# A change to a kernel

A Trainium2 kernel in raw Bass. Each change is traced through the code before it is run; then its result is given, and at the end why.

## The inputs

From the reference program:

~~~python
kernel_name = 'mk_macaron_d2_jaxref_r8_5c6e75'
~~~

The reference program's inputs, by name, type and shape:

~~~text
L0_attn_x: float32 [8, 512, 128]
L0_attn_A: float32 [32, 32]
L0_attn_Bm: float32 [32, 32]
L0_attn_C: float32 [128, 32]
L0_attn_D: float32 [128]
L0_attn_W_in: float32 [32, 128]
L0_attn_b_in: float32 [32]
L0_ffn_gate_w: float32 [8, 128]
L0_ffn_w1: float32 [8, 128, 512]
L0_ffn_b1: float32 [8, 512]
L0_ffn_w2: float32 [8, 512, 128]
L0_ffn_b2: float32 [8, 128]
L1_attn_w_qkv: float32 [128, 384]
L1_attn_w_out: float32 [128, 128]
L1_ffn_ln_gamma: float32 [128]
L1_ffn_ln_beta: float32 [128]
L1_ffn_mu: float32 [128, 16, 16]
L1_ffn_scale: float32 [1]
L1_ffn_w1: float32 [16, 128, 32]
L1_ffn_b1: float32 [16, 32]
L1_ffn_w2: float32 [16, 32, 128]
L1_ffn_b2: float32 [16, 128]
~~~

## The kernel

This version passes the check below. Parts that the changes do not touch are left out, as marked.

~~~python
from contextlib import ExitStack
import concourse.bass as bass
import numpy as np
from concourse import mybir
F32 = mybir.dt.float32
BF16 = mybir.dt.bfloat16
I32 = mybir.dt.int32
ALU = mybir.AluOpType
ACT = mybir.ActivationFunctionType
AX = mybir.AxisListType
P = 128
B, S, D = 8, 512, 128
T = B * S // P
TB = S // P
# ... lines 15 to 23 left out
H, DH = 16, 8
# ... lines 25 to 35 left out
R_COS, R_SIN, R_MQ, R_MK, R_ALL = 0, S, 2 * S, 2 * S + P, 2 * S + 2 * P
# ... lines 37 to 48 left out
def rotary_constants():
    c = np.zeros((P, R_ALL), np.float32)
    inv_freq = (1.0 / np.float32(10000.0) ** (np.arange(0, DH, 2, dtype=np.float32) / DH)).astype(np.float32)
    freqs = np.arange(S, dtype=np.float32)[None, :] * inv_freq[:, None]
    dim = (np.arange(P) // (H // 2)) % DH % (DH // 2)
    c[:, R_COS:R_COS + S] = np.cos(freqs)[dim]
    upper = (np.arange(P) // (H // 2)) % DH >= DH // 2
    c[:, R_SIN:R_SIN + S] = np.sin(freqs)[dim] * np.where(upper, 1, -1)[:, None]
# ... lines 57 to 62 left out
def peeled(engine, start, stop, body):
    body(start)
    with engine.Fori(start + 1, stop) as i:
        body(i)
class Chain:
    def __init__(self, engine, sem, n=0):
        self.engine, self.sem, self.n = engine, sem, n
# ... lines 70 to 77 left out
def build(nc, a, consts, rotary, out, xhat_dram, yrow_dram, stages="fsf"):
    ctx = ExitStack()
    with ctx:
# ... lines 81 to 97 left out
        xT = sb("xT", [P, 2, S])
        arena = sb("arena", [P, 2 * B * S])
# ... lines 100 to 182 left out
        cos, sin = rot[:, R_COS:R_COS + S], rot[:, R_SIN:R_SIN + S]
# ... lines 184 to 189 left out
        q_stack = [carve(arena, 4096 * i, (H, S), BF16) for i in range(2)]
        k_stack = [carve(arena2, 4096 * i, (H, S), BF16) for i in range(2)]
        prob_e = [carve(arena3, TB * E_LEN * i, (TB, E_LEN)) for i in range(2)]
        v_aug = [carve(arena4, 2048 * i, (TB, H, 32)) for i in range(2)]
        o_t = [carve(arena4, 4096 + 2048 * i, (TB, S)) for i in range(2)]
        raw = sb("raw", [P, 2, S])
        swapped = carve(arena2, 8192, (2, S))
        cut = sb("cut", [P, 2, 3, S], BF16)
        neg_m = sb("neg_m", [P, 2, TB, H])
        m_left = sb("m_left", [P, TB, DH])
        m_cut = sb("m_cut", [P, 2, TB, 3, H // 2], BF16)
        m_rows = carve(arena2, 10240, (2, S), BF16)[0:3 * H // 2]
        o_den = sb("o_den", [P, H])
        o_tok = carve(arena2, 9216, (TB, D))
        o_hd = arena2[:, 9728:9728 + S]
# ... lines 205 to 275 left out
        def setup_vector(dve, chain):
# ... lines 277 to 284 left out
            for w, n in ((0, 32), (1, 8)) if "f" in stages else ():
                v, left = bsplit[:, w, 0, 0:n], bsplit[:, w, 1, 0:n]
                part = [bparts[:, w, r, 0:n] for r in range(3)]
                chain(nc.vector.tensor_copy(part[0], v))
                chain(nc.vector.tensor_tensor(left, v, part[0], ALU.subtract))
                chain(nc.vector.tensor_copy(part[1], left))
                chain(nc.vector.tensor_tensor(part[2], left, part[1], ALU.subtract))
            dve.sem_inc(bias_cut, 1)
        def scan_setup_scalar(act):
# ... lines 294 to 302 left out
            act.sem_inc(placed_w, 1)
            for l in range(1, LEVELS):
# ... lines 305 to 307 left out
                act.sem_inc(pow_kept, 1)
# ... lines 309 to 328 left out
        def slots_unit_first(dve):
            dve.wait_ge(mixw_in, MIXW)
            nc.vector.tensor_tensor(mu_t[:, 0], mu[:], mu[:], ALU.mult).then_inc(mix_set[0], 1)
# ... lines 332 to 338 left out
        def slots_unit_last(dve, chain):
# ... lines 340 to 342 left out
            nc.vector.tensor_tensor(mu[:], mu[:], mu_t[:, 1], ALU.mult).then_inc(mix_set[3], 1)
# ... lines 344 to 350 left out
        def stats_take(dve, n, g):
            if n == len(stages) or ("take", n, g) in taken:
                return
            taken.add(("take", n, g))
# ... lines 355 to 364 left out
            nc.vector.tensor_tensor(st[:, 2, c], me, mo, ALU.add)
            nc.vector.tensor_tensor(st[:, 3, c], me, mo, ALU.subtract)
            stats_chain(nc.vector.tensor_tensor(st[:, 4, c], m2e, m2o, ALU.add))
            nc.vector.tensor_scalar(mean[:, c], st[:, 2, c], 0.5, None, ALU.mult)
            stats_chain(nc.vector.scalar_tensor_tensor(st[:, 5, c], st[:, 3, c], float(P // 4), st[:, 3, c], ALU.mult, ALU.mult))
            stats_chain(nc.vector.tensor_tensor(st[:, 6, c], st[:, 4, c], st[:, 5, c], ALU.add))
            scale, shift = ((1.0 + EPS) / P, EPS * EPS) if stages[n] == "m" else (1.0 / P, EPS)
            nc.vector.tensor_scalar(st[:, 7, c], st[:, 6, c], scale, shift, ALU.mult, ALU.add).then_inc(var_sem, 1)
        def stats_root(act, n, g):
            if n == len(stages) or ("root", n, g) in taken:
                return
            taken.add(("root", n, g))
# ... lines 377 to 379 left out
        def stats_finish(dve, n, g):
            if n == len(stages) or ("finish", n, g) in taken:
                return
            taken.add(("finish", n, g))
# ... lines 384 to 386 left out
            nc.vector.scalar_tensor_tensor(shift_by[:, c], mean[:, c], -1.0, rstd[:, c], ALU.mult, ALU.mult).then_inc(ready_sem, 1)
# ... lines 388 to 422 left out
        def ffn(n):
# ... lines 424 to 440 left out
            def vector(dve):
# ... lines 442 to 445 left out
                over_e = lambda v: v.unsqueeze(1).to_broadcast([P, E, T])
                over_t = lambda v: v.unsqueeze(2).to_broadcast([P, E, T])
                top, esum, prob, first, dest, lane, row = (r_t[:, k, :] for k in range(7))
                em = cst[:, C_EM:C_EM + E * T].rearrange("p (e t) -> p e t", e=E)
                chain(nc.vector.tensor_reduce(top, by_token(r_log[:]), AX.X, ALU.max))
                nc.vector.tensor_tensor(r_exp[:], r_log[:], over_e(top), ALU.subtract).then_inc(s["log_ready"], 1)
                chain(nc.vector.tensor_tensor(r_eq[:], r_log[:], over_e(top), ALU.is_equal))
                chain(nc.vector.tensor_tensor(r_scan[:], r_eq[:], em, ALU.mult))
# ... lines 454 to 457 left out
                chain(nc.vector.tensor_reduce(esum, by_token(r_log[:]), AX.X, ALU.add))
                chain(nc.vector.reciprocal(prob, esum))
                chain(nc.vector.tensor_scalar(prob, prob, 0.5, None, ALU.mult))
# ... lines 461 to 465 left out
                nc.vector.tensor_tensor_scan(flat(r_scan[:]), one, flat(r_tot[:]), 0.0, ALU.mult, ALU.add)
                chain(nc.vector.tensor_reduce(cnt, r_tot[:], AX.X, ALU.add))
                chain(nc.vector.tensor_scalar(r_ei[:, 0, :], cnt, float(P - 1), None, ALU.add))
                chain(nc.vector.tensor_scalar(r_ei[:, 1, :], r_ei[:, 0, :], 7, None, ALU.logical_shift_right))
                chain(nc.vector.tensor_copy(tiles, r_ei[:, 1, :]))
                nc.vector.tensor_tensor_scan(tiles_to, one[:, 0:E], tiles, 0.0, ALU.mult, ALU.add)
                chain(nc.vector.tensor_tensor_scan(cnt_to, one[:, 0:E], cnt, 0.0, ALU.mult, ALU.add))
                nc.vector.tensor_tensor(r_a, tiles_to, tiles, ALU.subtract)
                chain(nc.vector.tensor_tensor(r_b, cnt_to, cnt, ALU.subtract))
                chain(nc.vector.scalar_tensor_tensor(off, r_a, float(P), r_b, ALU.mult, ALU.subtract))
                chain(nc.vector.tensor_tensor(r_scan[:], r_scan[:], r_tot[:], ALU.subtract))
                chain(nc.vector.tensor_tensor(r_scan[:], r_scan[:], over_t(off), ALU.add))
                chain(nc.vector.tensor_tensor(flat(r_scan[:]), flat(r_scan[:]), bank[3][:, 0:256], ALU.add))
                chain(nc.vector.tensor_tensor(r_scan[:], r_scan[:], r_one[:], ALU.mult))
                chain(nc.vector.tensor_reduce(dest, by_token(r_scan[:]), AX.X, ALU.add))
# ... lines 481 to 489 left out
                ramp = cst[:, C_TILE:C_TILE + ROWS].unsqueeze(1).to_broadcast([P, T, ROWS])
                tcol = cst[:, C_TCOL:C_TCOL + T].unsqueeze(2).to_broadcast([P, T, ROWS])
                chain(nc.vector.tensor_tensor(tile_hot[:, 2], ramp, row.unsqueeze(2).to_broadcast([P, T, ROWS]), ALU.is_equal))
                nc.vector.tensor_tensor(tile_hot[:, 0], tile_hot[:, 2], tcol, ALU.mult)
                nc.vector.tensor_scalar(tile_hot[:, 1], tile_hot[:, 2], cst[:, C_P1:C_P1 + 1], None, ALU.mult).then_inc(s["hot_ready"], 1)
                ends = r_e[0:1, 2, :].unsqueeze(1).to_broadcast([1, ROWS, E])
                tile_no = cst[0:1, C_TILE:C_TILE + ROWS].unsqueeze(2).to_broadcast([1, ROWS, E])
                chain(nc.vector.tensor_tensor(expert_cmp[:], ends, tile_no, ALU.is_le))
                chain(nc.vector.tensor_reduce(expert_f[:], expert_cmp[:], AX.X, ALU.add))
# ... lines 499 to 502 left out
                chain(nc.vector.scalar_tensor_tensor(token, inv[:, 0:ROWS], float(P), inv[:, ROWS:], ALU.mult, ALU.add))
                chain(nc.vector.tensor_scalar(pad, token, 0.0, float(NOWHERE), ALU.is_equal, ALU.mult))
                nc.vector.tensor_scalar(gather_row[:], token, -1.0, 0.0, ALU.add, ALU.max)
                nc.vector.scalar_tensor_tensor(scatter_row[:], token, -1.0, pad, ALU.add, ALU.add).then_inc(s["rows_ready"], 1)
# ... lines 507 to 527 left out
                for g in range(GROUPS):
                    dve.wait_ge(back[g], at["back"][g] + 16)
                    for t in range(GT * g, GT * g + GT):
                        nc.vector.scalar_tensor_tensor(x[:, t, :], yback[:, t, :], prob[:, t:t + 1], x[:, t, :],
                                                       ALU.mult, ALU.add).then_inc(x_done[n + 1], 1)
# ... lines 533 to 647 left out
        def scan(n):
            s = {k: sem(f"s{n}_{k}") for k in (
                "v normed turned xT_ready u_mm u_kept ub_mm level_mm level_done d_added y_mm").split()}
            at = dict.fromkeys(s, 0)
            def vector(dve):
# ... lines 653 to 656 left out
                for l in range(LEVELS):
                    for g in range(2):
                        dve.wait_ge(s["level_mm"], 2 * l + g + 1)
                        dve.wait_ge(s["level_done"], 2 * l + g + 1)
                        nc.vector.tensor_tensor(half(state, g), half(state, g), bank[6 + g][:], ALU.add).then_inc(s["level_done"], 1)
                for b in range(B):
# ... lines 663 to 665 left out
                    nc.vector.tensor_tensor(tiles, tiles, bank[4 + b % 4][:], ALU.add).then_inc(x_done[n + 1], TB)
# ... lines 667 to 670 left out
            def gpsimd(pool):
                pool.wait_ge(scanw_in, 16 * (2 + 3 * NJ))
                with pool.Fori(0, B) as b:
                    pool.wait_ge(s["normed"], TB * b + TB)
                    tiles = x[:, bass.ds(TB * b, TB), :]
                    pool.tensor_tensor(tiles, tiles, d_rep[:].unsqueeze(1).to_broadcast([P, TB, D]), ALU.add).then_inc(s["d_added"], 1)
# ... lines 677 to 727 left out
        def mix(n):
            s, at = mix_sems, {k: v * stages[:n].count("m") for k, v in MIX_COUNTS.items()}
            def centre_vector(dve, g):
                dve.wait_ge(ready_sem, GROUPS * n + g + 1)
                for t in range(GT * g + BY_ACT, GT * g + GT):
                    nc.vector.tensor_scalar(xn[:, t, :], x[:, t, :], mean[:, t:t + 1], rstd[:, t:t + 1],
                                            ALU.subtract, ALU.mult).then_inc(s["centered_v"], 1)
            after_finish[n] = centre_vector
            def vector(dve):
# ... lines 737 to 740 left out
                for b in range(B):
                    dve.wait_ge(s["scaled"], at["scaled"] + b + 1)
                    tiles = xn[:, TB * b:TB * b + TB, :]
                    nc.vector.tensor_tensor(tiles, tiles, beta[:].unsqueeze(1).to_broadcast([P, TB, D]), ALU.add).then_inc(s["xn"], 1)
                norm, unit = st[:, 3, :], st[:, 4, :]
                for half in range(2):
# ... lines 747 to 750 left out
                    nc.vector.tensor_scalar(unit[:, c], unit[:, c], mscale[:, 0:1], None, ALU.mult).then_inc(s["unit_ready"], 1)
# ... lines 752 to 767 left out
                def keep_in(b):
                    dve.wait_ge(s["in_mm"], at["in_mm"] + b + 1)
                    dve.wait_ge(s["weights"], at["weights"] + b + 1)
                    for j in range(2):
                        nc.vector.tensor_scalar(slot_in[:, j, :], bank[1][:, j * D:j * D + D], inv_d[:, bass.ds(b, 1), j:j + 1], None,
                                                ALU.mult).then_inc(s["in_kept"], 1)
# ... lines 774 to 789 left out
                chain(nc.vector.tensor_scalar(inv_c[:], inv_c[:], 0.5, None, ALU.mult))
                chains["m"] = chain.n
                for h in range(2):
                    for j in range(2):
                        dve.wait_ge(s["out_mm"], at["out_mm"] + 2 * h + j + 1)
                        nc.vector.tensor_tensor(slot_out[:, h, 4 * j:4 * j + 4, :], bank[2 + 2 * h + j][:].rearrange("p (b d) -> p b d", b=4),
                                                mb2[:, h, :].unsqueeze(1).to_broadcast([P, 4, D]), ALU.add).then_inc(s["out_kept"], 1)
                for b in range(B):
                    dve.wait_ge(s["y_mm"], at["y_mm"] + b + 1)
                    for k in range(TB):
                        t = TB * b + k
                        nc.vector.scalar_tensor_tensor(x[:, t, :], bank[Y_BANK[b % 4]][:, k * D:k * D + D], inv_c[:, t:t + 1], x[:, t, :],
                                                       ALU.mult, ALU.add).then_inc(x_done[n + 1], 1)
# ... lines 803 to 805 left out
            def gpsimd(pool):
                pool.wait_ge(mixw_in, MIXW)
                for b in range(B):
# ... lines 809 to 814 left out
                    pool.tensor_tensor(tiles, tiles, gamma[:].unsqueeze(1).to_broadcast([P, TB, D]), ALU.mult).then_inc(s["scaled"], 1)
                def units(b):
# ... lines 817 to 821 left out
                    pool.tensor_tensor(xh[:, TB * h:TB * h + TB, :], xn[:, tiles, :], st[:, 4, tiles].unsqueeze(2).to_broadcast([P, TB, D]),
                                       ALU.mult).then_inc(s["unit"], 1)
# ... lines 824 to 935 left out
                    for m in range(2):
                        pe.wait_ge(s[f"kept_c{m}"], at[f"kept_c{m}"] + b + 1)
                        for k in range(2):
                            for j in range(2):
                                c = SLOTS * k + P * j
                                last = pe.transpose(bank[6 + m][:, c:c + P], disp_s[:, h, j, (2 * m + k) * P:(2 * m + k + 1) * P], ident)
                        last.then_inc(s[f"turn_d{m}"], 1)
                def slots_in(b, h):
                    for m in range(2):
                        pe.wait_ge(s[f"kept_d{m}"], at[f"kept_d{m}"] + b + 1)
                    for j in range(2):
                        for k in range(TB):
                            last = pe.matmul(bank[1][:, j * D:j * D + D], disp[:, h, k, j * P:j * P + P], xn[:, bass.ds(TB * b + k, 1), :],
                                             start=(k == 0), stop=(k == TB - 1))
                    last.then_inc(s["in_mm"], 1)
                def turn_slots(b):
                    pe.wait_ge(s["in_kept"], at["in_kept"] + 2 * b + 2)
                    if later(b):
                        pe.wait_ge(s["slotT"], at["slotT"] + b)
                    for j in range(2):
                        last = pe.transpose(bank[1][:, SLOTS + j * P:SLOTS + j * P + P], slot_in[:, j, :], ident)
                    last.then_inc(s["in_turned"], 1)
                def step(b, h):
                    turn_tokens(b + 1, 1 - h)
                    if later(b):
                        turn_slots(b - 1)
                    turn_c(b, h)
                    logits_c(b + 1, 1 - h)
                    turn_d(b, h)
                    logits_d(b + 1, 1 - h)
                    slots_in(b, h)
                turn_tokens(0, 0)
                logits_c(0, 0)
                logits_d(0, 0)
                step(0, 0)
                step(1, 1)
                step(2, 0)
                with pe.Fori(1, 3) as i:
                    step(2 * i + 1, 1)
                    step(2 * i + 2, 0)
                turn_slots(6)
                turn_c(7, 1)
                turn_d(7, 1)
                slots_in(7, 1)
                turn_slots(7)
                pe.wait_ge(s["slotT"], at["slotT"] + B)
                pe.wait_ge(mixw_in, MIXW)
                for g in range(MG):
                    if g >= 2:
                        pe.wait_ge(s["h_gelu"], at["h_gelu"] + MG * (g - 1))
                    for q in range(MG):
                        last = pe.matmul(bank[g % 2][MH * q:MH * q + MH, 0:P], mw1[:, MG * g + q, :],
                                         slotT[:, MG * g + q].rearrange("p b s -> p (b s)"), start=True, stop=True)
                    last.then_inc(s["h_mm"], 1)
                for h in range(2):
                    pe.wait_ge(s["h_gelu"], at["h_gelu"] + MG * (2 * h + 2))
                    for j in range(2):
                        for b in range(4 * j, 4 * j + 4):
                            for g in (2 * h, 2 * h + 1):
                                r = 64 * (g % 2)
                                last = pe.matmul(bank[2 + 2 * h + j][r:r + 64, (b % 4) * D:(b % 4) * D + D],
                                                 hid_diag[:, g, b].rearrange("p q s -> p (q s)"), mw2[:, g, :], start=True, stop=True)
                        last.then_inc(s["out_mm"], 1)
                pe.wait_ge(s["out_kept"], at["out_kept"] + 4)
                for b in range(B):
                    if b >= 4:
                        pe.wait_ge(x_done[n + 1], TB * (b - 3))
                    for k in range(TB):
                        for j in range(2):
                            last = pe.matmul(bank[Y_BANK[b % 4]][:, k * D:k * D + D], combT[:, j, b, k * P:k * P + P], slot_out[:, j, b, :],
                                             start=(j == 0), stop=(j == 1))
                    last.then_inc(s["y_mm"], 1)
            return dict(sync=lambda sp: None, vector=vector, scalar=scalar, tensor=tensor, gpsimd=gpsimd)
# ... lines 1009 to 1021 stand in the diff
            def active(i, step):
                if not isinstance(i, int):
                    return True
                lo, hi = RANGE[step if step in RANGE else step[0]]
                return lo <= i <= hi
            before = {}
            count = 0
            for i in range(-1, B + 2):
                before[i] = count
                count += sum(active(i, step) for _, step in STEPS)
            def uses_before(i):
                return before[i] if isinstance(i, int) else before[2] + len(STEPS) * (i - 2)
            def odd_jobs(i, hh):
                base = uses_before(i)
                for k, (slot, step) in enumerate(st for st in STEPS if active(i, st[1])):
                    if slot == hh:
                        yield step, base + k
            def maxing(i):
                return not isinstance(i, int) or 0 <= i < B
            def exping(i):
                return not isinstance(i, int) or 1 <= i <= B
            SUM_BLOCKS = {1: (0,), 2: (1,), 3: (2, 3)}
            def groups(i, hh):
                if hh % 4:
                    g = hh // 4 - 1
                    b = i - 1
                    if g < 0:
                        g, b = 3, i - 2
                    if not isinstance(i, int) or 0 <= b < B:
                        yield b, g, 4 * b + g
            MAX_UNITS = ((0, (3,)), (1, (2, 0)), (2, (1,)))
            UNITS = {}
            for hh in range(H):
                UNITS[hh] = [("a", hh, hh + hh // 2)]
                if hh % 2:
                    UNITS[hh].append(("b", hh, hh + hh // 2 + 1))
            N_UNITS = H + H // 2
            def turns(engine, body):
                for i in (-1, 0, 1):
                    body(i, i % 2)
                with engine.Fori(1, 3) as r:
                    for par in range(2):
                        body(2 * r + par, par)
                for i in range(6, B + 2):
                    body(i, i % 2)
            def tensor(pe):
                pe.wait_ge(att_w, 1)
                def step_(i, par, step, m):
                    nxt = 1 - par
                    to = bank[7]
                    if m is not None and not (isinstance(m, int) and m == 0):
                        pe.wait_ge(s["misc_read"], m)
                    if step == "xt":
                        for k in range(TB):
                            pe.wait_ge(s["normed"], TB * (i + 1) + k + 1)
                            last = pe.transpose(to[:, k * P:k * P + P], xh[:, 4 * nxt + k, :], ident)
                    elif step[0] == "p":
                        last = pe.matmul(to[:], wqk[:, int(step[1]), :], xT[:, nxt, :], start=True, stop=True)
                    elif step == "v":
                        for k in range(TB):
                            last = pe.matmul(to[:, k * P:k * P + P], xT[:, par, k * P:k * P + P], wqkv[:, 2 * D:], start=True, stop=True)
                    elif step[0] == "m":
                        half = int(step[1])
                        pe.wait_ge(s["m_cut"], 2 * i + 1 if half == 0 else 2 * i)
                        for k in range(TB):
                            last = pe.transpose(to[0:3 * HALF, :].bitcast(BF16)[:, k * P:k * P + P],
                                                m_cut[:, half, k].rearrange("p c h -> p (c h)"), ident_bf[:])
                    elif step[0] == "n":
                        pe.wait_ge(s["sums_read"], TB * (i - 1))
                        k = int(step[1])
                        for g in range(TB):
                            last = pe.transpose(to[:, g * P:g * P + P], o_t[par][:, g, k * P:k * P + P], ident)
                    elif step == "to":
                        for k in range(TB):
                            last = pe.transpose(to[:, k * P:k * P + P], o_tok[:, k, :], ident)
                    elif step == "wo":
                        for k in range(TB):
                            last = pe.matmul(to[:, k * P:k * P + P], o_hd[:, k * P:k * P + P], wout[:], start=True, stop=True)
                    last.then_inc(s["misc_mm"], 1)
                def maxima(i, par, hh, unit, blocks):
                    half = hh // HALF
                    if hh % HALF == 0 and unit == 0:
                        pe.wait_ge(stack_in[half], 16 * 2 * len(Q_PART) * (i + 1))
                    number = 3 * (H * i + hh) + unit
                    to = bank[number % 2 if isinstance(i, int) else (3 * hh + unit) % 2]
                    if not (isinstance(i, int) and number < 2):
                        pe.wait_ge(s["max_read"], number - 1)
                    for col, k in zip((0, 3 * P), blocks):
                        n_keys = (k + 1) * P
                        pe.matmul(to[:, col:col + n_keys], q_stack[par][0:STACK, hh, k * P:k * P + P], k_stack[par][0:STACK, hh, 0:n_keys],
                                  start=True, stop=False)
                        last = pe.matmul(to[:, col + k * P:col + n_keys], ident_bf[:], mask_q[:], start=False, stop=True)
                    last.then_inc(s["max_mm"], 1)
                def exponents(i, par, hh, which):
                    prev = 1 - par
                    rows = STACK + 3
                    if hh % HALF == 0:
                        pe.wait_ge(m_in[hh // HALF], 16 * i)
                    for kind, h, u in UNITS[hh][which:which + 1]:
                        number = N_UNITS * (i - 1) + u
                        b0 = 2 + 2 * (u % 2)
                        if not (isinstance(i, int) and number < 2):
                            pe.wait_ge(s["prob"], number - 1)
                        for head, k, to in (((h, 0, bank[b0][:]), (h, 1, bank[b0 + 1][:, 0:3 * P]), (h, 3, bank[b0 + 1][:, 3 * P:])) if kind == "a"
                                            else ((h - 1, 2, bank[b0][:, 0:2 * P]), (h, 2, bank[b0][:, 2 * P:]))):
                            pe.matmul(to, k_stack[prev][0:rows, head, k * P:k * P + P], q_stack[prev][0:rows, head, k * P:], start=True, stop=False)
                            last = pe.matmul(to[:, 0:P], ident_bf[:], mask_k[:], start=False, stop=True)
                        last.then_inc(s["exp_mm"], 1)
                def sums(b, g, number, vpar, blocks):
                    if blocks[0] == 0:
                        pe.wait_ge(s["prob"], N_UNITS * b + 6 * g + 6)
                        pe.wait_ge(s["values"], b + 1)
                        if later(number):
                            pe.wait_ge(s["sums_read"], number)
                    for k in blocks:
                        for j in range(4):
                            last = pe.matmul(bank[6][32 * j:32 * j + 32, k * P:], v_aug[vpar][:, k, 4 * g + j, :],
                                             prob_e[g % 2][:, j, E_AT[k]:E_AT[k] + S - k * P], start=(k == 0), stop=(k == TB - 1))
                    if blocks[-1] == TB - 1:
                        last.then_inc(s["sums_mm"], 1)
                def body(i, par):
                    for hh in range(H):
                        for turn, (unit, blocks) in enumerate(MAX_UNITS):
                            if maxing(i):
# ... lines 1146 to 1152 stand in the diff
                                for step, m in odd_jobs(i, hh):
                                    step_(i, par, step, m)
                turns(pe, body)
            def vector(dve):
                chain = Chain(dve, s["v"])
                if n == stages.index("a"):
                    dve.wait_ge(attw_in, 48)
                    nc.vector.tensor_copy(ident_bf[:], ident)
                    nc.vector.tensor_copy(mask_q[:], rot[:, R_MQ:R_MQ + P])
                    nc.vector.tensor_copy(mask_k[:], rot[:, R_MK:R_MK + P])
                    for m in range(2):
                        w = wqkv[:, m * D:m * D + D].rearrange("p (a h d) -> p a d h", a=2, d=DH)
                        for half in range(2):
                            last = nc.vector.tensor_copy(wqk[:, m, :].rearrange("p (a d h) -> p a d h", a=2, d=DH)[:, half], w[:, half])
# ... lines 1167 to 1172 stand in the diff
                                frm = bank[number % 2 if isinstance(i, int) else (3 * hh + unit) % 2]
                                dve.wait_ge(s["max_mm"], number + 1)
                                for col, k in zip((0, 3 * P), blocks):
                                    last = nc.vector.tensor_reduce(neg_m[:, par, k, hh:hh + 1], frm[:, col:col + (k + 1) * P], AX.X, ALU.max, negate=True)
                                last.then_inc(s["max_read"], 1)
                            if hh % HALF == HALF - 1:
                                half = hh // HALF
                                dve.wait_ge(s["max_read"], 3 * (H * i + hh) + 3)
                                v = neg_m[:, par, :, HALF * half:HALF * half + HALF]
                                c = [m_cut[:, half, :, r, :] for r in range(3)]
                                for op in ((c[0], v), (m_left[:], v, c[0]), (c[1], m_left[:]), (c[2], m_left[:], c[1])):
                                    if len(op) == 2:
                                        ins = nc.vector.tensor_copy(*op)
                                    else:
                                        ins = nc.vector.tensor_tensor(*op, ALU.subtract)
                                    last = ins.then_inc(s["den"], 1)
                                    den_count[0] += 1
                                    dve.wait_ge(s["den"], den_at(i))
                                dve.sem_inc(s["m_cut"], 1)
                        for step, m in odd_jobs(i, hh):
                            if step[0] == "m":
                                half = int(step[1])
                                dve.wait_ge(s["misc_mm"], m + 1)
                                prior = (i - 1 if half else i)
                                if not (isinstance(prior, int) and prior < 1):
                                    dve.wait_ge(m_in[half], 16 * prior)
                                nc.vector.tensor_copy(m_rows[:, half, :], bank[7][0:3 * HALF, :].bitcast(BF16)[:, 0:S]).then_inc(s["m_rows"], 1)
                                dve.wait_ge(s["m_rows"], rows_count(i, half))
                                dve.sem_inc(s["misc_read"], 1)
                            elif step[0] == "n":
                                k = int(step[1])
                                dve.wait_ge(s["misc_mm"], m + 1)
                                got = bank[7][:].rearrange("p (h c) -> p h c", c=32)
                                nc.vector.reciprocal(o_den[:], got[:, :, DH]).then_inc(s["den"], 1)
                                den_count[0] += 1
                                dve.wait_ge(s["den"], den_at(i))
                                nc.vector.tensor_tensor(o_tok[:, k, :].rearrange("p (h c) -> p h c", c=DH), got[:, :, 0:DH],
                                                        o_den[:].unsqueeze(2).to_broadcast([P, H, DH]), ALU.mult).then_inc(s["misc_read"], 1)
                            elif step == "wo":
                                dve.wait_ge(s["misc_mm"], m + 1)
                                tiles = x[:, bass.ds(TB * (i - 2), TB), :]
                                nc.vector.tensor_tensor(tiles, tiles, bank[7][:].rearrange("p (k d) -> p k d", k=TB), ALU.add).then_inc(x_done[n + 1], TB)
                                dve.wait_ge(x_done[n + 1], TB * (i - 1))
                                dve.sem_inc(s["misc_read"], 1)
                den_count = [0]
                den_base = {}
                def den_at(i):
                    if isinstance(i, int):
                        return den_count[0]
                    return den_count[0] + 24 * (i // 2 - 1) if False else den_loop(i)
                def den_loop(i):
                    return loop_den[0] + den_count[0] - loop_den[1]
                def rows_count(i, half):
# ... lines 1226 to 1233 stand in the diff
                        loop_den[0] = den_count[0] + 24 * (r - 1)
                        for par in range(2):
                            body(2 * r + par, par)
                        assert den_count[0] - loop_den[1] == 24
                    den_count[0] += 24
                    for i in range(6, B + 2):
                        if i == B + 1:
                            for g in range(GROUPS - 1):
                                stats_after(dve, n + 1, g)
                        body(i, i % 2)
                    stats_after(dve, n + 1, GROUPS - 1)
                turns_v()
            def scalar(act):
                for g in range(GROUPS):
                    stats_root(act, n, g)
                act.wait_ge(ready_sem, GROUPS * n + GROUPS)
                def body(i, par):
                    if i == B + 1 if isinstance(i, int) else False:
                        for g in range(GROUPS - 1):
                            stats_root(act, n + 1, g)
                    nxt = 1 - par
                    for hh in range(H):
                        if hh == 0 and active(i, "xt"):
                            if not (isinstance(i, int) and i < 1):
                                act.wait_ge(s["misc_mm"], uses_before(i) - 1)
                            for k in range(TB):
                                t = bass.ds(TB * (i + 1) + k, 1)
                                nc.scalar.activation(xh[:, 4 * nxt + k, :], x[:, t, :], ACT.Identity, bias=shift_by[:, t],
                                                     scale=rstd[:, t]).then_inc(s["normed"], 1)
                        if exping(i):
                            for kind, h, u in UNITS[hh]:
                                number = N_UNITS * (i - 1) + u
                                b0 = 2 + 2 * (u % 2)
                                g = hh // 4
                                if hh % 4 == 0 and kind == "a" and not (isinstance(i, int) and 4 * (i - 1) + g - 1 < 1):
                                    act.wait_ge(s["sums_mm"], 4 * (i - 1) + g - 1)
                                act.wait_ge(s["exp_mm"], number + 1)
                                if kind == "a":
                                    frm = psum_pair[u % 2]
                                    to = prob_e[g % 2][:, h % 4, 0:2 * S]
                                else:
                                    frm = bank[b0][:].rearrange("p (h c) -> p h c", h=2)
                                    to = prob_e[g % 2][:, h % 4 - 1:h % 4 + 1, E_AT[2]:E_AT[2] + 2 * P]
                                nc.scalar.activation(to, frm, ACT.Exp, scale=DH ** -0.5).then_inc(s["prob"], 1)
                        for b, g, number in groups(i, hh):
                            if hh % 4 != 3:
                                continue
                            vpar = par if g == 3 else 1 - par
                            act.wait_ge(s["sums_mm"], number + 1)
                            nc.scalar.copy(o_t[vpar][:, g, :], bank[6][:]).then_inc(s["sums_read"], 1)
                        for step, m in odd_jobs(i, hh):
                            if step == "xt":
                                act.wait_ge(s["misc_mm"], m + 1)
                                nc.scalar.copy(xT[:, nxt, :], bank[7][:]).then_inc(s["misc_read"], 1)
                            elif step[0] == "p":
                                r = int(step[1])
                                act.wait_ge(s["misc_mm"], m + 1)
                                if later(i + 1):
                                    act.wait_ge(s["rope_read"], i + 1)
                                nc.scalar.copy(raw[:, r, :], bank[7][:]).then_inc(s["misc_read"], 1)
                            elif step == "v":
                                act.wait_ge(s["misc_mm"], m + 1)
                                act.wait_ge(s["set_up"], 6)
                                nc.scalar.copy(v_aug[par][:, :, :, 0:DH], bank[7][:].rearrange("p (k h d) -> p k h d", k=TB, h=H)).then_inc(s["values"], 1)
                                act.wait_ge(s["values"], i + 1)
                                act.sem_inc(s["misc_read"], 1)
                            elif step == "to":
                                act.wait_ge(s["misc_mm"], m + 1)
                                nc.scalar.copy(o_hd[:], bank[7][:]).then_inc(s["misc_read"], 1)
                turns(act, body)
            def gpsimd(pool):
                if n and stages[n - 1] == "m":
                    pool.wait_ge(mix_sems["h_mm"], MG * stages[:n].count("m"))
                elif n:
                    pool.wait_ge(x_done[n], T)
                pool.wait_ge(zeroed, 2)
                setup = Chain(pool, s["set_up"])
                for i in range(2):
                    setup(pool.memset(k_stack[i][32:64].rearrange("p h t -> p (h t)").bitcast(F32), ONE_ONE))
                for i in range(2):
                    setup(pool.memset(v_aug[i][:], 0.0))
                    setup(pool.memset(v_aug[i][:, :, :, DH:DH + 1], 1.0))
                for b in (1, 2):
                    rotate(pool, pool, b)
                with pool.Fori(3, 7) as b:
                    rotate(pool, pool, b)
                rotate(pool, pool, 7)
# ... lines 1321 to 1346 stand in the diff
                pool.sem_inc(s["rope_read"], 1)
                pool.sem_inc(s["parts"], 1)
            def sync(sp):
                sp.wait_ge(s["set_up"], 2)
                def maximum(b, par, half):
                    sp.wait_ge(s["m_rows"], 2 * b + 1 + half)
                    sp.dma_start(q_stack[par][STACK:STACK + 3, HALF * half:HALF * half + HALF, :], m_rows[:, half, :]).then_inc(m_in[half], 16)
                def swap(i):
                    off = [k for k, st in enumerate(x for x in STEPS if active(i, x[1])) if st[1] == "p1"][0]
                    sp.wait_ge(s["misc_read"], uses_before(i) + off + 1)
                    for r in range(4):
                        to = 32 * (r ^ 1)
                        sp.dma_start(swapped[to:to + 32], raw[32 * r:32 * r + 32]).then_inc(swap_in, 16)
                def stack(b, par, half):
                    if half == 0:
                        sp.wait_ge(s["parts"], b + 1)
                    if not (isinstance(b, int) and b < 2):
                        sp.wait_ge(s["exp_mm"], N_UNITS * (b - 2) + N_UNITS // 2 * (half + 1))
                    for r in range(len(Q_PART)):
                        for m, to, part in ((0, q_stack, Q_PART), (1, k_stack, K_PART)):
                            sp.dma_start(to[par][DH * r:DH * r + DH, HALF * half:HALF * half + HALF, :],
                                         cut[64 * half:64 * half + 64, m, part[r], :]).then_inc(stack_in[half], 16)
                def body(i, par):
                    if not isinstance(i, int) or 1 <= i <= B:
                        maximum(i - 1, 1 - par, 1)
                    if active(i, "xt"):
                        swap(i)
                    if maxing(i):
                        maximum(i, par, 0)
                    if active(i, "xt"):
                        for half in range(2):
                            stack(i + 1, 1 - par, half)
                turns(sp, body)
            return dict(sync=sync, vector=vector, scalar=scalar, tensor=tensor, gpsimd=gpsimd)
        kinds = {"f": ffn, "s": scan, "m": mix, "a": attention}
        parts = [kinds[k](n) for n, k in enumerate(stages)]
        block = ctx.enter_context(nc.Block())
        @block.sync
        def _(sp):
            load_sync(sp)
            for part in parts:
                part["sync"](sp)
            to = out.rearrange("b (k p) d -> p (b k) d", p=P)
            for g in range(GROUPS):
                sp.wait_ge(x_done[len(stages)], GT * g + GT)
                sp.dma_start(to[:, GT * g:GT * g + GT, :], x[:, GT * g:GT * g + GT, :]).then_inc(stored_out, 16)
            sp.wait_ge(stored_out, 16 * GROUPS)
        @block.scalar
        def _(act):
            load_scalar(act)
            for part in parts:
                part["scalar"](act)
        @block.vector
        def _(dve):
            for g in range(GROUPS):
                stats_after(dve, 0, g)
            setup_vector(dve, Chain(dve, sem("setup_v")))
            if early:
                slots_unit_first(dve)
            for part in parts:
                part["vector"](dve)
        @block.gpsimd
        def _(pool):
            setup_gpsimd(pool)
            for part in parts:
                part["gpsimd"](pool)
        @block.tensor
        def _(pe):
            setup_tensor(pe)
            for part in parts:
                part["tensor"](pe)
STAGES = "fsfmam"
def kernel(**inputs):
    import concourse.bacc as bacc
# ... lines 1421 to 1426 left out
    out = nc.dram_tensor("out", (B, S, D), F32, kind="ExternalOutput").ap()
    xhat_dram = nc.dram_tensor("xhat_rows", (B * S, D), F32).ap()
    yrow_dram = nc.dram_tensor("result_rows", (B * S, D), F32).ap()
    build(nc, {k[3:]: v for k, v in ap.items()}, ap["in_consts"], ap["in_rotary"], out, xhat_dram, yrow_dram, STAGES)
    return run_bass_kernel_spmd(nc, [arrays], core_ids=[0]).results[0]["out"]
~~~

## The check

Each version is built for the chip and then run in the instruction-level simulator with its race detector on. The run must end, and the outputs must be finite and agree with the reference within bounds. A version can fail by a data race, a semaphore race, a deadlock, NaN or inf, wrong values, a read of memory that it has not written, or a refusal by the build. The simulator fills memory that was never written with NaN and refuses most reads of bytes that still belong to an earlier tile.

## Change 1, to the kernel above

~~~diff
--- before.py
+++ after.py
@@ -1009,13 +1009,13 @@
         def attention(n):
             s = {k: sem(f"a{n}_{k}") for k in (
                 "v normed misc_mm misc_read rope_v parts max_mm max_read exp_mm "
-                "prob values sums_mm sums_read m_cut m_rows den set_up rope_read tick".split())}
+                "prob values sums_mm sums_read m_cut m_rows den set_up rope_read sines".split())}
             stack_in = [sem(f"a{n}_stack_in{i}") for i in range(2)]
             m_in = [sem(f"a{n}_m_in{i}") for i in range(2)]
             swap_in = sem(f"a{n}_swap_in")
             at = dict.fromkeys(s, 0)
             HALF = H // 2
-            STEPS = ((0, "xt"), (1, "m1"), (2, "p0"), (3, "p1"), (7, "n0"), (8, "n1"), (9, "m0"),
+            STEPS = ((0, "xt"), (1, "p0"), (2, "p1"), (3, "m1"), (7, "n0"), (8, "n1"), (9, "m0"),
                      (10, "n2"), (11, "n3"), (12, "to"), (13, "wo"), (15, "v"))
             RANGE = {"x": (-1, B - 2), "p": (-1, B - 2), "m1": (1, B), "m0": (0, B - 1), "n": (2, B + 1), "t": (2, B + 1),
                      "w": (2, B + 1), "v": (0, B - 1)}
@@ -1146,7 +1146,7 @@
                                 maxima(i, par, hh, unit, blocks)
                             if exping(i) and turn < len(UNITS[hh]):
                                 exponents(i, par, hh, turn)
-                            if turn == 1:
+                            if turn == 0:
                                 for b, g, number in groups(i, hh):
                                     sums(b, g, number, par if g == 3 else 1 - par, SUM_BLOCKS[hh % 4])
                             if turn == (1 if hh % 2 == 0 else 2):
@@ -1167,6 +1167,9 @@
                     last.then_inc(att_w, 1)
                 def body(i, par):
                     for hh in range(H):
+                        if hh == 6 and active(i, "xt"):
+                            dve.wait_ge(swap_in, 16 * 4 * (i + 2))
+                            nc.vector.tensor_tensor(swapped[:], swapped[:], sin.unsqueeze(1).to_broadcast([P, 2, S]), ALU.mult).then_inc(s["sines"], 1)
                         if maxing(i):
                             for unit, blocks in MAX_UNITS:
                                 number = 3 * (H * i + hh) + unit
@@ -1226,8 +1229,9 @@
                     return 2 * i if half else 2 * i + 1
                 loop_den = [0, 0]
                 def turns_v():
+                    body(-1, 1)
                     rotate(dve, nc.vector, 0)
-                    for i in (-1, 0, 1):
+                    for i in (0, 1):
                         body(i, i % 2)
                     with dve.Fori(1, 3) as r:
                         loop_den[1] = den_count[0]
@@ -1321,26 +1325,24 @@
             def rotate(pool, issue, b):
                 off = [k for k, st in enumerate(x for x in STEPS if active(b - 1, x[1])) if st[1] == "p1"][0]
                 pool.wait_ge(s["misc_read"], uses_before(b - 1) + off + 1)
-                pool.wait_ge(swap_in, 16 * 4 * (b + 1))
+                for m in range(2):
+                    issue.tensor_tensor(raw[:, m, :], raw[:, m, :], cos, ALU.mult).then_inc(s["rope_v"], 1)
+                pool.wait_ge(s["sines"], b + 1)
                 for m in range(2):
                     part = [cut[:, m, r, :] for r in range(3)]
-                    done = 14 * b + 7 * m + 2
+                    done = 12 * b + 5 * m + 2
                     v, w = raw[:, m, :], swapped[:, m, :]
-                    issue.tensor_tensor(v, v, cos, ALU.mult).then_inc(s["rope_v"], 1)
-                    issue.tensor_tensor(w, w, sin, ALU.mult).then_inc(s["rope_v"], 1)
                     pool.wait_ge(s["rope_v"], done)
-                    issue.tensor_tensor(v, v, w, ALU.add).then_inc(s["rope_v"], 1)
-                    pool.wait_ge(s["rope_v"], done + 1)
                     if m == 0 and later(b):
                         for half in range(2):
                             pool.wait_ge(stack_in[half], 16 * 2 * len(Q_PART) * b)
-                    pool.sem_inc(s["tick"], 1)
-                    issue.tensor_copy(part[0], v).then_inc(s["rope_v"], 1)
+                    issue.tensor_tensor(part[0], v, w, ALU.add).then_inc(s["rope_v"], 1)
+                    pool.wait_ge(s["rope_v"], done + 1)
+                    issue.tensor_tensor(v, v, w, ALU.add).then_inc(s["rope_v"], 1)
                     pool.wait_ge(s["rope_v"], done + 2)
+                    issue.tensor_tensor(part[1], v, part[0], ALU.subtract).then_inc(s["rope_v"], 1)
+                    pool.wait_ge(s["rope_v"], done + 3)
                     issue.tensor_tensor(v, v, part[0], ALU.subtract).then_inc(s["rope_v"], 1)
-                    pool.wait_ge(s["rope_v"], done + 3)
-                    pool.sem_inc(s["tick"], 1)
-                    issue.tensor_copy(part[1], v).then_inc(s["rope_v"], 1)
                     pool.wait_ge(s["rope_v"], done + 4)
                     issue.tensor_tensor(part[2], v, part[1], ALU.subtract).then_inc(s["rope_v"], 1)
                     pool.wait_ge(s["rope_v"], done + 5)
~~~

### Trace

1. Hunks in order.
- Semaphore `tick` is dropped and `sines` added.
- `STEPS`: `p0`, `p1` move to slots 1 and 2 and `m1` to slot 3. This touches bank 7, `misc_mm`, `misc_read`.
- PE `sums` is issued at `turn == 0` (bank 6, `prob_e`, `v_aug`).
- DVE at `hh == 6` waits `swap_in` and multiplies all of `swapped` by `sin`, incrementing `sines`.
- `turns_v`: `body(-1, 1)` now runs before `rotate(dve, nc.vector, 0)`.
- `rotate`: the `swap_in` wait goes. The cos products on `raw` come first, then a wait on `sines`; the sum is written twice (to `part[0]` and to `v`), and the subtractions are rearranged. `rope_v` uses stride 12 per b.

2. `rope_v` counts. Each b gives 2 cos increments, then per m five operations: add to `part[0]`, add to `v`, subtract to `part[1]`, subtract to `v`, subtract to `part[2]`. The total is 2 + 10 = 12, matching `done = 12 * b + 5 * m + 2`. For b=0, m=0 the waits are 2,3,4,5,6,7; for m=1 `done` is 7, through 12. For b=3 the start is 38, after 36 + 2. The counts close.

3. Arithmetic. `part[0]` = bf16(v+w), v = v+w, `part[1]` = bf16(v - part0), v = v - part0, `part[2]` = v - part1. This is the same three-way cut as before, with the read of old `v` by `part[0]` waited on (`done + 1`) before `v` is overwritten. `cut` is guarded by `pool.wait_ge(stack_in[half], ...)` ahead of its first write. Values are right if the inputs are.

4. `STEPS` order. At i=-1 the uses are xt, p0, p1 with numbers 0, 1, 2; at i=0 `before[0]` is 3. `odd_jobs` and `off` both derive from the list, so m1 moving after p1 shifts both consistently. Does `m1` at slot 3 come too late for `exponents`, half 1? That half waits `m_in[1] >= 16 * i` at hh=8, while DVE serves m1 at hh=3 and SP issues `maximum(i - 1, 1 - par, 1)` before `swap(i)`. There is no cycle. PE's m1 waits `m_cut` 2*i, filled at hh=15 of the turn before.

5. Sums at turn 0. For hh=5, g=0, b=i-1 it needs `prob >= 24*b + 6`. Units 0 to 5 come from heads 0 to 3, all issued by PE at hh ≤ 3. For hh=1, g=3, b=i-2 it needs 24*(b+1), all issued in the previous turn. `sums_read >= number` is posted by ACT at a preceding hh%4==3, whose `sums_mm` was issued by PE earlier. This closes.

6. DVE at hh=6. For i=-1 the wait is 64, for i=2 it is 256, and for i=6 it is 512. Swap(i) posts four DMAs of 16, so after swap(i) the count is 64*(i+2). Could this wait block? Swap(i) waits only for p1's `misc_read`; ACT's copy of p0 waits `rope_read >= i + 1`, meaning rotate of b=i, which needs `sines >= i + 1` from DVE's turn i-1. SP's preceding `maximum(i-1, ..., 1)` needs `m_rows` 2*i, posted at hh=3. No cycle. Can swap(i+1) increment `swap_in` early? It needs raw refilled after rotate i+1, which needs the very `sines` that follows this wait. It cannot.

7. Start-up. `body(-1, 1)` has `maxing` and `exping` false and only the hh=6 job: it waits `swap_in` 64, posts `sines` = 1, then `rotate` 0 waits `sines >= 1`. The swap for i=-1 depends on ACT and PE only (`rope_read` is skipped by `later(0)` if that helper means a later trip; its definition is left out). For b=0 `raw` is overwritten only after DVE has passed `swap_in` 64, so the swap DMAs have finished reading.

8. `raw` for b=1 on the pool. Who else touches `raw`? SP's `swap(0)` waits `s["misc_read"], uses_before(i) + off + 1` and then runs `sp.dma_start(swapped[to:to + 32], raw[32 * r:32 * r + 32])`. With i=0, the first uses are xt, p0, p1, so off=2, and the threshold is 3+2+1 = 6. Pool waits `s["misc_read"], uses_before(b - 1) + off + 1`, also 6. Its next instruction is `issue.tensor_tensor(raw[:, m, :], raw[:, m, :], cos, ALU.mult)`, in place. The four DMAs read all 128 partitions of `raw`, both m. Formerly `pool.wait_ge(swap_in, 16 * 4 * (b + 1))` stood between.

9. Does anything else order them? The `sines` wait, which does imply `swap_in` through DVE, comes after both cos products. The pool's previous work for b=1 is its memsets of `k_stack` and `v_aug`; for b=2 it is rotate 1. Neither depends on swap(b-1). SP's `misc_read` wait orders the DMA after ACT's copy, not before the pool's write. The Trainium skill's DMA page says that the ordering available is the DMA's completion semaphore, and nothing makes the multiply wait for it here, so the DMA read may well fall after the multiply starts. If the multiply lands first, `swapped` receives raw·cos instead of raw. The read by DMA and the write by pool are unordered.

10. Later trips. b=3 in `Fori(3, 7)` has the same shape: pool at `misc_read` 's p1 value for i=2, swap(2) on the same value. So b=1 to 7 are all affected; only b=0 escapes through DVE's program position.

11. Remaining places. `swapped` is written by swap(i) only after rotate b=i has finished (via ACT's `rope_read` wait), and read by pool after `sines`. It spans words 8192 to 9216 of `arena2`, clear of `o_tok` at 9216. The sin operand broadcasts [P,1,S] to [P,2,S] and is legal on DVE. `tick` has no printed user left. These close.

12. Weighing. Counts, step order and progress all hold, so no deadlock is expected. The fault is the removed `swap_in` wait ahead of the in-place cos product: an unordered SBUF write against a DMA read on every schedule, first for b=1. Wrong values could follow, but a race detector should report the conflict first. The forecast is a data race on `raw`.

Verdict before the run: it fails with a data race (chance of passing: 4 in 100).

### Result

The version failed with a data race.

~~~text
RaceCondition: Single-core race (core 0)
WRITE(raw) without proper synchronization with prior op READ(raw) that updates a4_swap_in to 80, but this WRITE only waited on a4_swap_in >= 64. The prior op is SDMA packets on HWDGE queue of SP (qSPDynamicHW) engines 0,1,2,3,4,5,6,7,8,9,10,11,12,13,14,15 (#97 on engine 0).
Prior Instruction I-197 :  SP DMACopy wait:S[a4_misc_read]>=6 out=[dt.float32@arena2_set+352256:[[10752, 32], [1, 1024]]] in=[dt.float32@raw_set:[[1024, 32], [1, 1024]]] queue=qSPDynamicHW mode=Copy oob_is_err=True cce_op=AluOpType.bypass single_packet=False ant_dge_precooked=False  update:S[a4_swap_in]+=16
Current Instruction I-6519 :  PL TensorTensor wait:S[a4_misc_read]>=6 out=[dt.float32@raw_set:[[1024, 128], [1, 512]]] in=[dt.float32@raw_set:[[1024, 128], [1, 512]], dt.float32@rot_set:[[1280, 128], [1, 512]]] op=AluOpType.mult  update:S[a4_rope_v]++1
~~~

## Trying a fix

Steps 8 and 9 found this fault. I-197 is a DMA of `swap(0)` reading `raw` and raising `a4_swap_in` to 80; I-6519 is the pool's cos product for b=1, known only to follow 64. A `swap_in` wait for 128 must precede that product; one line in `rotate` covers every b and leaves the `sines` wait later.

~~~diff
--- before.py
+++ after.py
@@ -1326,4 +1326,5 @@
                 off = [k for k, st in enumerate(x for x in STEPS if active(b - 1, x[1])) if st[1] == "p1"][0]
                 pool.wait_ge(s["misc_read"], uses_before(b - 1) + off + 1)
+                pool.wait_ge(swap_in, 16 * 4 * (b + 1))
                 for m in range(2):
                     issue.tensor_tensor(raw[:, m, :], raw[:, m, :], cos, ALU.mult).then_inc(s["rope_v"], 1)
~~~

For b=1 the wait needs all eight DMAs of swaps -1 and 0, so no cos product overwrites a row still being read. The next swap follows `rope_read` of this rotation, so its increments are ordered after the wait, in the loop too. DVE needs nothing from the pool to reach the same count, so no cycle appears. The remaining risk is a second race in the reordered steps or sums that this one hid. Chance of passing: 90 in 100.

The patched version passed the check.

The run confirms that the patched version passes the simulator's check; it was not run on a chip. The patch cures the fault, and gives up the overlap of the cos products with the swap's DMAs. The wait on `sines`, moved above those products, would order them too. The forecast's "DVE needs nothing from the pool" is false: the swaps need `set_up` 2, and from `swap(1)` on the pool's `rope_read`. Both come from pool work that stands before the added wait which counts that swap, so there is still no cycle.

## Why change 1 failed

The deciding rule comes from the Trainium skill's DMA page: only the full completion increment tells that a DMA has finished, so a compute instruction that overwrites the source of an SP DMA has to wait for it, or for an increment that itself follows that completion. Before the change, the `swap_in` wait in `rotate` stood ahead of the first write to `raw`. A chip could be harmed too: a late read puts raw·cos into `swapped`. No chip run shows it (not run).

The trace in hindsight. One remark in step 7 is false: it says that the swap for i=-1 depends on ACT and PE only, but `sync` begins with `sp.wait_ge(s["set_up"], 2)`, which the pool's first memsets post. The patched version keeps that wait and ends, so progress is not harmed. Steps 8 and 9 decided the case and hold. Step 10's spread to b=1 through 7 agrees with the code, but the message shows only b=1. Step 7's escape for b=0 rests on DVE program order; the left-out definition of `later` does not matter there, since for i=-1 the wait that it guards is for `rope_read` of at least 0, which always holds. The patched version adds only the `swap_in` wait, so the rest of the change (the new `STEPS` order, sums at turn 0, the 12-count of `rope_v`, the sin product on DVE) passes the simulator with it. The trace named no second fault, and the run showed none.

To carry over. When a change moves an in-place write ahead of the wait that covered a DMA reading the same buffer, check that a wait on that DMA's own completion, or on an increment that itself follows that completion, still precedes the first such write; two engines released by the same semaphore value are not ordered with each other by that value alone.
